# A change to a kernel

A Trainium2 kernel in raw Bass. Each change is traced through the code before it is run; then its result is given, and at the end why.

## The inputs

From the reference program:

~~~python
kernel_name = 'mk_lm_tower_d2_tok_ids1024_r4_b787ae'
~~~

The reference program's inputs, by name, type and shape:

~~~text
x: int32 [16, 128]
mask_BS_i1_0: int32 [16, 128]
itok_BS_0_511: int32 [16, 128]
L0_tok_word_emb: float32 [30522, 256]
L0_tok_pos_emb: float32 [128, 256]
L0_tok_type_emb: float32 [2, 256]
L0_tok_ln_gamma: float32 [256]
L0_tok_ln_beta: float32 [256]
L0_attn_Wq: float32 [256, 256]
L0_attn_bq: float32 [256]
L0_attn_Wk: float32 [256, 256]
L0_attn_bk: float32 [256]
L0_attn_Wv: float32 [256, 256]
L0_attn_bv: float32 [256]
L0_attn_Wo: float32 [256, 256]
L0_attn_bo: float32 [256]
L0_attn_Wfc: float32 [256, 256]
L0_attn_bfc: float32 [256]
L0_attn_proj: float32 [44, 16]
L0_ffn_prototypes: float32 [32, 256]
L0_ffn_B: float32 [32, 16, 256]
L0_ffn_A: float32 [32, 256, 16]
L0_ffn_bias: float32 [32, 256]
L0_ffn_temp: float32 []
L1_attn_Wq: float32 [256, 256]
L1_attn_Wk: float32 [256, 256]
L1_attn_Wv: float32 [256, 256]
L1_attn_Wo: float32 [256, 256]
L1_ffn_W1: float32 [1024, 256]
L1_ffn_b1: float32 [1024]
L1_ffn_W2: float32 [256, 1024]
L1_ffn_b2: float32 [256]
~~~

## The kernel

This version passes the check below. Parts that the changes do not touch are left out, as marked.

~~~python
from contextlib import ExitStack
import numpy as np
import concourse.bass as bass
from concourse import mybir
ALU = mybir.AluOpType
ACT = mybir.ActivationFunctionType
F32 = mybir.dt.float32
F16 = mybir.dt.float16
BF16 = mybir.dt.bfloat16
I32 = mybir.dt.int32
U32 = mybir.dt.uint32
AX_X = mybir.AxisListType.X
P = 128
D = 256
KC = D // P
TILES = 16
H = 16
DH = D // H
M = 44
HP = H // 2
MP = 2 * M
VA = DH + 1
PROTO = 32
RANK = 16
R2 = PROTO * RANK
F1 = 1024
FC = F1 // P
VOCAB, POS, TYPES = 30522, 128, 2
FEATURE_EPS = 1e-4
EMB_EPS, LN_EPS, QUANT_EPS = 1e-12, 1e-5, 1e-5
HIDDEN_SCORE = -1e30
SLOT = 64
PARTS = 3 * DH
KEYS = H * SLOT + DH
SPLIT_W = KEYS + H * SLOT
WS = 256.0
SKEW = {"E": -1, "P": 0, "F": 1, "R": 2, "M": 3}
FIRST_STEP, LAST_STEP = -1, TILES - 1 + SKEW["M"]
LOOP_FROM, LOOP_TO = SKEW["M"] + 1, TILES - 2
class Step:
    def __init__(self, i):
        self.i = i
        self.static = isinstance(i, int)
        self.first = self.static and i == FIRST_STEP
    def has(self, stage):
        return not self.static or 0 <= self.i - SKEW[stage] < TILES
    def tile(self, stage):
        return self.i - SKEW[stage]
    def before(self, stage):
        t = self.i - SKEW[stage]
        return min(max(t, 0), TILES) if self.static else t
    def after(self, stage):
        return self.before(stage) + (1 if self.has(stage) else 0)
    def next_gather(self):
        return not self.static or 0 <= self.i + 2 < TILES
def wait(eng, sem, count):
    if not (isinstance(count, int) and count <= 0):
        eng.wait_ge(sem, count)
def program(nc, A, out):
    with ExitStack() as ctx:
        def sb(name, shape, dt=F32):
            return ctx.enter_context(nc.sbuf_tensor(name, shape, dt))
        def sem(name):
            return ctx.enter_context(nc.semaphore(name))
        PS = ctx.enter_context(nc.psum_tensor("PS", [P, 8, 512], F32))
# ... lines 66 to 80 left out
        proj = sb("proj", [P, 8 * M])
        half_sq = sb("half_sq", [P, KC, H])
        ones = sb("ones", [P, P])
        ident = sb("ident", [P, P])
        ident_b = sb("ident_b", [P, P], BF16)
        ident_h = sb("ident_h", [P, P], F16)
        head_row = sb("head_row", [H, H, P], F16)
        pair_mask = sb("pair_mask", [MP, HP, 2 * VA])
        protoT = sb("protoT", [P, KC, PROTO])
        protoT2 = sb("protoT2", [P, KC, PROTO])
        proto_sq = sb("proto_sq", [P, KC, PROTO])
        p2 = sb("p2", [1, PROTO])
        fbT = sb("fbT", [P, KC, R2])
# ... lines 94 to 108 left out
        SPLITS = {"wqkT": (wqkT, 2 * D), "wvT": (wvT, D), "fbT": (fbT, R2), "protoT2": (protoT2, PROTO),
                  "rwqk": (rwqk, 2 * D), "rwv": (rwv, D)}
        whi = {k: sb(f"{k}_hi", [P, KC, n], F16) for k, (_, n) in SPLITS.items()}
        wlo = {k: sb(f"{k}_lo", [P, KC, n], F16) for k, (_, n) in SPLITS.items()}
        w1 = sb("w1", [P, KC * F1])
        w2 = sb("w2", [P, FC * D])
        wneg = sb("wneg", [P, F1])
        w1q = sb("w1q", [P, KC, F1], F16)
        w2q = sb("w2q", [P, FC, D], F16)
        absum = sb("absum", [P, 2])
        thr = sb("thr", [P, 4])
# ... lines 120 to 122 left out
        def slots(o):
            return split[:, 0:2 * H * SLOT].rearrange("p (h s) -> p h s", s=SLOT)[:, :, o:o + DH]
        def h_of(t):
            return hres[:, bass.ds(t, 1), :].rearrange("p a n -> p (a n)")
# ... lines 127 to 131 left out
        LNS = ("E", "P", "F", "R", "M")
# ... lines 133 to 135 left out
        xn = {x: sb(f"xn{x}", [P, D]) for x in "PFRM"}
        xhi = {x: sb(f"xhi{x}", [P, KC, P], F16) for x in "PFRM"}
        xlo = {x: sb(f"xlo{x}", [P, KC, P], F16) for x in "PFRM"}
        qkT = sb("qkT", [P, 4, P])
        sqT = sb("sqT", [P, 4, P])
# ... lines 141 to 175 left out
        rot = sb("rot", [P, 2 * H, DH])
        split = sb("split", [P, SPLIT_W], F16)
        vhi = sb("vhi", [P, H, VA], F16)
        vlo = sb("vlo", [P, H, VA], F16)
        rT = sb("rT", [P, 2 * H // 2, P], F16)
        negmax = sb("negmax", [P, H], F16)
        negmaxT = sb("negmaxT", [H, P], F16)
        phi = sb("phi", [P, 4, 4, P], F16)
        pfull = sb("pfull", [P, 4, 4, P])
        plo = sb("plo", [P, 4, 4, P], F16)
        rden = sb("rden", [P, H])
        rout = sb("rout", [P, D])
        roT = sb("roT", [P, KC, P])
        mh = sb("mh", [P, FC, P])
        mhi = sb("mhi", [P, FC, P], F16)
        mlo = sb("mlo", [P, FC, P], F16)
        hb = sb("hb", [P, D])
        outb = sb("outb", [P, D])
# ... lines 194 to 217 left out
        rv_ps = sem("rv_ps"); vhi_ok = sem("vhi_ok"); vlo_ok = sem("vlo_ok"); rT_ps = sem("rT_ps")
        rqT_ok = sem("rqT_ok"); rkT_ok = sem("rkT_ok"); rothi_ok = sem("rothi_ok"); rotlo_ok = sem("rotlo_ok")
        s1_ps = sem("s1_ps"); rmax_ok = sem("rmax_ok"); nmT_ps = sem("nmT_ps"); nmT_ok = sem("nmT_ok")
        s2_ps = sem("s2_ps"); phi_ok = sem("phi_ok"); plo_ok = sem("plo_ok"); pv_ps = sem("pv_ps"); ro_ok = sem("ro_ok")
        roT_ps = sem("roT_ps"); roT_ok = sem("roT_ok"); wo_ps = sem("wo_ps"); hR_ok = sem("hR_ok")
        xlo_ok = {x: sem(f"xlo_ok_{x}") for x in "PFRM"}; whi_ok = sem("whi_ok"); wlo_ok = sem("wlo_ok")
        m_ps = sem("m_ps"); mh_ok = sem("mh_ok"); mlo_ok = sem("mlo_ok"); hb_ok = sem("hb_ok")
        y2_ps = sem("y2_ps"); out_ok = sem("out_ok"); stored = sem("stored")
        N_LOAD = {"E": 2, "P": 8, "F": 5, "R": 5, "M": 4}
        G_CONST, V_CONST = 14, 9
        block = ctx.enter_context(nc.Block())
        @block.sync
        def _(sp):
            def get(x, dst, src):
                sp.dma_start(dst, src).then_inc(load[x], 16)
# ... lines 233 to 265 left out
        def _(g):
            def held(sem_, count):
                wait(g, sem_, count)
                g.sem_inc(g_held, 1)
            tables = (A["word"], A["pos"], A["type"])
            def gather(t):
                held(idx_ok, t)
                g.tensor_copy(idx[:, :].unsqueeze(2), ids[:, :, bass.ds(t, 1)]).then_inc(idx_ok, 1)
                held(idx_ok, t + 1)
                for k in range(3):
                    g.indirect_dma_start(emb[:, k, :], None, tables[k],
                                         bass.IndirectOffsetOnAxis(idx[:, k:k + 1], 0)).then_inc(gathered, 16)
# ... lines 278 to 286 left out
            g.wait_ge(g_const, 10)
            g.affine_select(out=ident[:, :], in_=ident[:, :], compare_op=ALU.not_equal, fill=1.0, base=0,
                            pattern=[[-1, P]], channel_multiplier=1).then_inc(g_const, 1)
            g.affine_select(out=half_sq[:, :, :], in_=half_sq[:, :, :], compare_op=ALU.is_ge, fill=0.0, base=0,
                            pattern=[[P, KC], [-DH, H]], channel_multiplier=1).then_inc(g_const, 1)
            g.affine_select(out=mask_f[:, 0, :], in_=mask_f[:, 0, :], compare_op=ALU.is_ge, fill=HIDDEN_SCORE,
                            base=0, pattern=[[-1, P]], channel_multiplier=1).then_inc(g_const, 1)
            g.affine_select(out=mask_f[:, 1, :], in_=mask_f[:, 1, :], compare_op=ALU.is_ge, fill=HIDDEN_SCORE,
                            base=0, pattern=[[1, P]], channel_multiplier=-1).then_inc(g_const, 1)
            g.affine_select(out=pair_mask[:, :, 0:VA], in_=pair_mask[:, :, 0:VA], compare_op=ALU.is_ge, fill=0.0,
                            base=M - 1, pattern=[[0, HP], [0, VA]], channel_multiplier=-1).then_inc(g_const, 1)
            g.affine_select(out=pair_mask[:, :, VA:], in_=pair_mask[:, :, VA:], compare_op=ALU.is_ge, fill=0.0,
                            base=-M, pattern=[[0, HP], [0, VA]], channel_multiplier=1).then_inc(g_const, 1)
            g.wait_ge(g_const, 16)
            g.affine_select(out=half_sq[:, :, :], in_=half_sq[:, :, :], compare_op=ALU.is_ge, fill=0.0, base=DH - 1,
                            pattern=[[-P, KC], [DH, H]], channel_multiplier=-1).then_inc(g_const, 1)
            g.wait_ge(load["E"], 16 * N_LOAD["E"])
            def ln_power(x, t, eps_col):
                wait(g, ln_v[x], 3 * t + 2)
                g.tensor_tensor(rstd[x][:, 0:1], mv[x][:, 1:2], consts[:, eps_col:eps_col + 1], ALU.add)\
                    .then_inc(ln_g[x], 1)
                wait(g, ln_g[x], 2 * t + 1)
                g.tensor_tensor(rstd[x][:, 1:2], rstd[x][:, 0:1], consts[:, 0:1], ALU.pow).then_inc(ln_g[x], 1)
            def step(s):
                if s.has("R"):
                    t = s.tile("R")
                    wait(g, rope_ok, 3 * t + 3)
                    wait(g, rothi_ok, 3 * t)
                    g.tensor_tensor(rot[:, :, :].rearrange("p h d -> p (h d)"), rc[:, :], rs[:, :], ALU.add)\
                        .then_inc(rot_ok, 1)
                if s.has("E"):
                    t = s.tile("E")
                    wait(g, gathered, 48 * t + 48)
                    g.tensor_tensor(esum1[:, :], emb[:, 0, :], emb[:, 1, :], ALU.add).then_inc(e_sum, 1)
                    wait(g, e_sum, 2 * t + 1)
                    g.tensor_tensor(esum[:, :], esum1[:, :], emb[:, 2, :], ALU.add).then_inc(e_sum, 1)
                if s.has("R"):
                    t = s.tile("R")
                    wait(g, rothi_ok, 3 * t + 1)
                    g.tensor_tensor(slots(32), rot[:, :, :], slots(16), ALU.subtract).then_inc(rotlo_ok, 1)
                if s.has("M"):
                    t = s.tile("M")
                    if s.static and t == 0:
                        g.wait_ge(load["M"], 16 * N_LOAD["M"])
                    wait(g, hR_ok, t + 1)
                    wait(g, out_ok, t)
                    g.tensor_tensor(hb[:, :], h_of(t), b2[:, :], ALU.add).then_inc(hb_ok, 1)
                    wait(g, mh_ok, 2 * t + 2)
                    wait(g, y2_ps, t)
                    g.tensor_tensor(mlo[:, :, :], mh[:, :, :], mhi[:, :, :], ALU.subtract).then_inc(mlo_ok, 1)
                if s.has("F"):
                    t = s.tile("F")
                    wait(g, near_ok, t + 1)
                    g.tensor_tensor(dist[:, :], near[:, :], halves[:, :], ALU.pow).then_inc(dist_ok, 1)
                if s.has("E"):
                    t = s.tile("E")
                    ln_power("E", t, 1)
                    wait(g, ln_v["E"], 3 * t + 3)
                    g.tensor_tensor(escaled[:, :], ehat[:, :], gamma[:, :], ALU.mult).then_inc(e_out, 1)
                    wait(g, e_out, 2 * t + 1)
                    g.tensor_tensor(h_of(t), escaled[:, :], beta[:, :], ALU.add).then_inc(e_out, 1)
                if s.has("E"):
                    t = s.tile("E")
                    if s.first:
                        ln_power("P", t, 2)
                    if s.next_gather():
                        gather(t + 1)
                    if not s.first:
                        ln_power("P", t, 2)
                if s.has("F"):
                    ln_power("R", s.tile("F"), 2)
                if s.has("P"):
                    ln_power("F", s.tile("P"), 2)
                if s.has("R"):
                    ln_power("M", s.tile("R"), 2)
# ... lines 362 to 368 left out
        def _(v):
            def held(sem_, count):
                wait(v, sem_, count)
                v.sem_inc(v_held, 1)
            def bc(ap, shape):
                return ap.to_broadcast(shape)
# ... lines 375 to 383 left out
            def norm_sums(x, t, src, sem_, count):
                held(sem_, count)
                v.bn_stats(stats[x][:, :], src).then_inc(ln_v[x], 1)
            def norm_join(x, t):
                held(ln_v[x], 3 * t + 1)
                v.bn_aggr(mv[x][:, :], stats[x][:, :]).then_inc(ln_v[x], 1)
            def norm_stats(x, t, src, sem_, count):
                norm_sums(x, t, src, sem_, count)
                norm_join(x, t)
            def norm_apply(x, t, src, dst):
                wait(v, ln_g[x], 2 * t + 2)
                v.tensor_scalar(dst, src, mv[x][:, 0:1], rstd[x][:, 1:2], ALU.subtract, ALU.mult)\
                    .then_inc(ln_v[x], 1)
            def td(bank):
                return PS[:, bank:bank + 2, 0:8 * M].rearrange("p b (h m) -> p b h m", m=M)
            def heads(tile_):
                return tile_[:, :].rearrange("p (b h m) -> p b h m", b=2, m=M)
            def per_head(ap):
                return bc(ap.rearrange("p (b h) -> p b h", b=2).unsqueeze(3), [P, 2, 8, M])
            def setup_p():
                v.wait_ge(proj_in, 16 * 8)
                v.tensor_scalar(proj[:, :], proj[:, :], 0.5, None, ALU.mult).then_inc(s_const, 1)
                v.memset(va[:, :, :], 1.0).then_inc(s_const, 1)
                v.wait_ge(s_const, 2)
                v.wait_ge(wof_ps, 3)
                v.tensor_copy(wof[:, :, :], PS[:, 4:6, 0:D]).then_inc(wof_ok, 1)
                v.wait_ge(load["P"], 16 * N_LOAD["P"])
                v.tensor_tensor(bof[:, :], PS[:, 6, 0:D], bfc[:, :], ALU.add).then_inc(wof_ok, 1)
                v.wait_ge(wof_ok, 2)
            def split_weights(name, n):
                v.wait_ge(whi_ok, n)
                v.scalar_tensor_tensor(out=wlo[name][:, :, :], in0=SPLITS[name][0][:, :, :], scalar=WS,
                                       in1=whi[name][:, :, :], op0=ALU.mult, op1=ALU.subtract).then_inc(wlo_ok, 1)
# ... lines 417 to 429 left out
                v.wait_ge(p2_ok, 7)
                v.wait_ge(p2_ps, 1)
                v.tensor_scalar(p2[:, :], PS[0:1, 6, 0:PROTO], -WS, None, ALU.mult).then_inc(p2_ok, 1)
                split_weights("fbT", 3)
                split_weights("protoT2", 4)
            def setup_constants():
                v.memset(split[:, :], 0.0).then_inc(tern_abs, 1)
                v.memset(vhi[:, :, :], 1.0).then_inc(tern_abs, 1)
                v.memset(vlo[:, :, :], 0.0).then_inc(tern_abs, 1)
            def setup_masks():
                v.wait_ge(g_const, 17)
                v.tensor_copy(ident_b[:, :], ident[:, :]).then_inc(tern_abs, 1)
                v.tensor_copy(ident_h[:, :], ident[:, :]).then_inc(tern_abs, 1)
                v.tensor_copy(head_row[:, :, :], bc(ident[0:H, 0:H].unsqueeze(2), [H, H, P])).then_inc(tern_abs, 1)
                v.tensor_copy(mask_qk[:, :, :], bc(mask_f[:, 0:1, :], [P, 4, P])).then_inc(tern_abs, 1)
                v.tensor_copy(mask_kq[:, :, :], bc(mask_f[:, 1:2, :], [P, 4, P])).then_inc(tern_abs, 1)
            def setup_r():
                v.wait_ge(load["R"], 16 * N_LOAD["R"])
                for table in (rope_cos, rope_sin):
                    v.tensor_scalar(table[:, 0:D], table[:, 0:D], 0.25 / WS, None, ALU.mult).then_inc(tern_abs, 1)
                    v.tensor_scalar(table[:, D:], table[:, D:], 1.0 / WS, None, ALU.mult).then_inc(tern_abs, 1)
            def abs_sum(k, w):
                v.wait_ge(load["M"], 16 * N_LOAD["M"])
                v.tensor_reduce(absum[:, k:k + 1], w[:, :], AX_X, ALU.add, apply_absolute_value=True)\
                    .then_inc(tern_abs, 1)
            def thresholds():
                v.wait_ge(tern_ps, 1)
                v.tensor_scalar(thr[:, 0:2], PS[:, 6, 0:2], 1.0 / (D * F1), QUANT_EPS, ALU.mult, ALU.add)\
                    .then_inc(tern, 1)
                v.wait_ge(tern, 1)
                v.tensor_scalar(thr[:, 2:4], thr[:, 0:2], -0.5, None, ALU.mult).then_inc(tern, 1)
                v.wait_ge(tern, 2)
                v.tensor_scalar(thr[:, 0:2], thr[:, 0:2], 0.5, None, ALU.mult).then_inc(tern, 1)
                v.wait_ge(tern, 3)
            def quantise(k, half):
                w, q = ((w1, w1q), (w2, w2q))[k]
                o, n = half * F1, 3 + 4 * k + 2 * half
                v.wait_ge(tern, n)
                v.tensor_scalar(wneg[:, :], w[:, o:o + F1], thr[:, 2 + k:3 + k], None, ALU.is_lt).then_inc(tern, 1)
                v.wait_ge(tern, n + 1)
                v.scalar_tensor_tensor(out=q[:, :, :].rearrange("p c n -> p (c n)")[:, o:o + F1], in0=w[:, o:o + F1],
                                       scalar=thr[:, k:k + 1], in1=wneg[:, :], op0=ALU.is_gt, op1=ALU.subtract)\
                    .then_inc(tern, 1)
            def setup_between(step_, place):
                if step_ == 1:
                    if place == 0:
                        setup_r()
                    elif place == 1:
                        split_weights("rwqk", 5)
                    elif place == 2:
                        split_weights("rwv", 6)
                    else:
                        abs_sum(place - 3, (w1, w2)[place - 3])
                elif step_ == 2 and place != 2:
                    quantise(*{0: (0, 0), 1: (0, 1), 3: (1, 0), 4: (1, 1)}[place])
            def x_lo(x, t, bank):
                wait(v, xT_ok[x], t + 1)
                v.tensor_tensor(xlo[x][:, :, :], PS[:, bank, 0:D].rearrange("p (c n) -> p c n", c=KC),
                                xhi[x][:, :, :], ALU.subtract).then_inc(xlo_ok[x], 1)
            def by_head(ap):
                return ap.rearrange("p (h d) -> p h d", d=DH)
            def step(s):
                if s.has("M"):
                    t = s.tile("M")
                    wait(v, xT_ps["M"], t)
                    norm_apply("M", t, h_of(t), xn["M"][:, :])
                if s.has("P"):
                    t = s.tile("P")
# ... lines 498 to 503 left out
                if s.has("R"):
                    t = s.tile("R")
# ... lines 506 to 508 left out
                if s.has("M"):
                    x_lo("M", s.tile("M"), 1)
# ... lines 511 to 516 left out
                if s.has("F"):
                    x_lo("F", s.tile("F"), 5)
                if s.has("R"):
                    t = s.tile("R")
# ... lines 521 to 524 left out
                if s.has("P"):
                    t = s.tile("P")
                    wait(v, v_ps, t + 1)
                    wait(v, ctx_ps, t)
                    v.scalar_tensor_tensor(out=va[:, :, 0:DH], in0=by_head(PS[:, 7, 0:D]), scalar=1.0 / WS,
                                           in1=by_head(bv[:, :]), op0=ALU.mult, op1=ALU.add).then_inc(v_ok, 1)
                if s.static:
                    setup_between(s.i, 0)
                if s.has("P"):
                    t = s.tile("P")
                    wait(v, tdk_ps, t + 1)
                    v.tensor_reduce(kmx[:, :].rearrange("p (b h) -> p b h", b=2), td(4), AX_X, ALU.max)\
                        .then_inc(kmx_ok, 1)
                if s.static:
                    setup_between(s.i, 1)
                if s.has("E"):
                    t = s.tile("E")
                    norm_stats("E", t, esum[:, :], e_sum, 2 * t + 2)
                if s.has("P"):
                    t = s.tile("P")
# ... lines 545 to 549 left out
                if s.has("F"):
                    t = s.tile("F")
# ... lines 552 to 555 left out
                if s.has("R"):
                    t = s.tile("R")
                    wait(v, rT_ps, t + 1)
                    wait(v, s2_ps, t)
                    v.tensor_copy(rT[:, 0:HP, :].rearrange("p c n -> p (c n)"), PS[:, 0, :].bitcast(F16))\
                        .then_inc(rqT_ok, 1)
                if s.has("F"):
                    t = s.tile("F")
# ... lines 564 to 571 left out
                if s.has("P"):
                    t = s.tile("P")
                    wait(v, kb_ok, t + 1)
                    wait(v, ke_ok, t)
                    v.tensor_tensor(heads(kd), td(4), per_head(kb[:, 0:H]), ALU.subtract).then_inc(kd_ok, 1)
                if s.static:
                    setup_between(s.i, 2)
                if s.has("R"):
                    t = s.tile("R")
                    wait(v, s1_ps, t + 1)
                    wait(v, nmT_ps, t)
                    v.tensor_reduce(negmax[:, :].rearrange("p (c j) -> p j c", j=4),
                                    PS[:, 0:4, :].rearrange("p j (c k) -> p j c k", c=4), AX_X, ALU.max,
                                    negate=True).then_inc(rmax_ok, 1)
                if s.has("E"):
                    t = s.tile("E")
                    norm_apply("E", t, esum[:, :], ehat[:, :])
                if s.has("F"):
                    t = s.tile("F")
# ... lines 591 to 593 left out
                if s.has("P"):
                    t = s.tile("P")
# ... lines 596 to 602 left out
                    v.tensor_tensor(heads(qd), td(4), per_head(qb[:, :]), ALU.subtract).then_inc(qd_ok, 1)
                if s.static:
                    setup_between(s.i, 3)
                if s.has("F"):
                    t = s.tile("F")
# ... lines 608 to 624 left out
                if s.has("M"):
                    t = s.tile("M")
                    wait(v, y2_ps, t + 1)
                    wait(v, hb_ok, t + 1)
                    wait(v, stored, 16 * t)
                    v.tensor_tensor(outb[:, :], PS[:, 6, 0:D], hb[:, :], ALU.add).then_inc(out_ok, 1)
                if s.has("E"):
                    t = s.tile("E")
                    norm_stats("P", t, h_of(t), e_out, 2 * t + 2)
                if s.has("F"):
                    t = s.tile("F")
# ... lines 636 to 638 left out
                if s.has("E"):
                    t = s.tile("E")
                    wait(v, xT_ps["P"], t)
                    norm_apply("P", t, h_of(t), xn["P"][:, :])
                if s.has("P"):
                    t = s.tile("P")
                    wait(v, ctx_ps, t + 1)
                    wait(v, o_ps, t)
                    v.tensor_tensor(ctxt[:, :, :], PS[0:MP, 6, 0:H * VA].rearrange("p (a b) -> p a b", a=HP),
                                    pair_mask[:, :, :], ALU.mult).then_inc(ctx_ok, 1)
                if s.static:
                    setup_between(s.i, 4)
                if s.has("R"):
                    t = s.tile("R")
# ... lines 653 to 656 left out
                if s.has("F"):
                    t = s.tile("F")
                    wait(v, hgT_ps, 2 * t + 2)
                    v.tensor_copy(gT[:, :], PS[0:PROTO, 6, 0:P]).then_inc(hgT_ok, 1)
                if s.has("R"):
                    t = s.tile("R")
# ... lines 663 to 666 left out
                if s.has("P"):
                    t = s.tile("P")
# ... lines 669 to 675 left out
                if s.has("F"):
                    t = s.tile("F")
# ... lines 678 to 680 left out
                if s.has("R"):
                    t = s.tile("R")
# ... lines 683 to 689 left out
                if s.has("F"):
                    t = s.tile("F")
                    norm_stats("R", t, h_of(t), hF_ok, t + 1)
                if s.has("F"):
                    t = s.tile("F")
                    wait(v, xT_ps["R"], t)
                    norm_apply("R", t, h_of(t), xn["R"][:, :])
                if s.has("E"):
                    t = s.tile("E")
                    wait(v, v_ps, t)
                    x_lo("P", t, 0)
                if s.has("P"):
                    t = s.tile("P")
# ... lines 703 to 707 left out
                if s.has("F"):
                    t = s.tile("F")
                    wait(v, rv_ps, t)
                    x_lo("R", t, 1)
                if s.has("R"):
                    t = s.tile("R")
                    wait(v, wo_ps, t + 1)
                    v.tensor_tensor(h_of(t), PS[:, 5, 0:D], h_of(t), ALU.add).then_inc(hR_ok, 1)
                if s.has("P"):
                    t = s.tile("P")
                    norm_sums("F", t, h_of(t), hP_ok, 2 * t + 2)
                if s.has("R"):
                    t = s.tile("R")
                    norm_sums("M", t, h_of(t), hR_ok, t + 1)
                if s.has("P"):
                    norm_join("F", s.tile("P"))
                if s.has("R"):
                    norm_join("M", s.tile("R"))
                if s.has("P"):
                    t = s.tile("P")
# ... lines 728 to 748 left out
        def _(a):
            def copy(dst, src, bias=0.0):
                return a.activation(dst, src, ACT.Identity if bias else ACT.Copy, bias=bias)
            def x_hi(x, t, bank, reader):
                wait(a, xT_ps[x], t + 1)
                wait(a, reader, t)
                copy(xhi[x][:, :, :], PS[:, bank, 0:D].rearrange("p (c n) -> p c n", c=KC)).then_inc(xT_ok[x], 1)
            def split_weights(name):
                a.activation(whi[name][:, :, :], SPLITS[name][0][:, :, :], ACT.Copy, scale=WS).then_inc(whi_ok, 1)
            def step(s):
                if s.has("F"):
                    x_hi("F", s.tile("F"), 5, proto_ps)
                if s.has("R"):
                    t = s.tile("R")
                    wait(a, rv_ps, t + 1)
                    wait(a, pv_ps, t)
                    if s.static:
                        a.wait_ge(tern_abs, 2)
                    a.activation(vhi[:, :, 0:DH], PS[:, 0, 0:D].rearrange("p (h d) -> p h d", d=DH), ACT.Copy,
                                 scale=1.0 / WS).then_inc(vhi_ok, 1)
                if s.has("M"):
                    x_hi("M", s.tile("M"), 1, m_ps)
                if s.has("P"):
                    t = s.tile("P")
# ... lines 773 to 775 left out
                if s.has("R"):
                    t = s.tile("R")
# ... lines 778 to 783 left out
                if s.has("F"):
                    t = s.tile("F")
# ... lines 786 to 789 left out
                if s.has("M"):
                    t = s.tile("M")
                    wait(a, m_ps, t + 1)
                    wait(a, mlo_ok, t)
                    for m in range(FC):
                        last = a.activation(mh[:, m, :], PS[:, 2 + m // 4, m % 4 * P:(m % 4 + 1) * P], ACT.Relu,
                                            bias=b1[:, m:m + 1])
                    last.then_inc(mh_ok, 1)
                    wait(a, mh_ok, 2 * t + 1)
                    wait(a, y2_ps, t)
                    copy(mhi[:, :, :], mh[:, :, :]).then_inc(mh_ok, 1)
                if s.has("R"):
                    t = s.tile("R")
                    wait(a, rT_ps, t + 1)
                    wait(a, s2_ps, t)
                    copy(rT[:, HP:, :].rearrange("p c n -> p (c n)"), PS[:, 1, :].bitcast(F16)).then_inc(rkT_ok, 1)
                if s.has("P"):
                    t = s.tile("P")
# ... lines 808 to 817 left out
                if s.has("R"):
                    t = s.tile("R")
                    wait(a, nmT_ps, t + 1)
                    wait(a, s2_ps, t)
                    copy(negmaxT[:, :], PS[0:H, 0, 0:P // 2].bitcast(F16)).then_inc(nmT_ok, 1)
                if s.has("F"):
                    t = s.tile("F")
# ... lines 825 to 827 left out
                if s.has("P"):
                    t = s.tile("P")
# ... lines 830 to 832 left out
                if s.has("R"):
                    t = s.tile("R")
# ... lines 835 to 842 left out
                if s.has("P"):
                    t = s.tile("P")
# ... lines 845 to 848 left out
                if s.has("P"):
                    t = s.tile("P")
# ... lines 851 to 853 left out
                if s.has("E"):
                    x_hi("P", s.tile("E"), 0, v_ps)
                if s.has("R"):
                    t = s.tile("R")
# ... lines 858 to 860 left out
                if s.has("F"):
                    x_hi("R", s.tile("F"), 1, rv_ps)
# ... lines 863 to 883 left out
        def _(pe):
            def transpose2(bank, x):
                for c in range(KC):
                    last = pe.transpose(PS[:, bank, c * P:(c + 1) * P], x[:, c * P:(c + 1) * P], ident[:, :])
                return last
            def token_major(dst, x, w):
                for c in range(KC):
                    last = pe.matmul(dst, x[:, c, :], w[:, c, :], start=(c == 0), stop=(c == KC - 1))
                return last
            def split_product(dst, x, w, first=True, last_=True):
                n = 0
                for c in range(KC):
                    for xp, wp in ((xhi, whi), (xhi, wlo), (xlo, whi)):
                        last = pe.matmul(dst, xp[x][:, c, :], wp[w][:, c, :], start=(first and n == 0),
                                         stop=(last_ and n == 3 * KC - 1))
                        n += 1
                return last
            def masks(banks, mask):
                for j in banks:
                    pe.matmul(PS[:, j, :], ident_b[:, :], mask[:, :, :].rearrange("p c k -> p (c k)"),
                              start=True, stop=False, skip_group_check=True)
            def features(bank, c0):
                for c in range(KC):
                    last = pe.matmul(PS[:, bank + c, 0:8 * M], qkT[:, c0 + c, :], proj[:, :], start=True, stop=True)
                return last
            def step(s):
                E_, P_, F_, R_, M_ = (s.has(x) for x in "EPFRM")
                e, p, f, r, m = (s.tile(x) for x in "EPFRM")
                if P_:
                    wait(pe, xT_ok["P"], p + 1)
                    wait(pe, xlo_ok["P"], p + 1)
                    wait(pe, oT_ok, p)
                    wait(pe, hF_ok, s.before("F"))
                    for j in range(4):
                        n = 0
                        for c in range(KC):
# ... lines 920 to 938 left out
                if M_:
                    wait(pe, ln_v["M"], 3 * m + 3)
                    wait(pe, xlo_ok["R"], s.before("F"))
                    wait(pe, phi_ok, 4 * s.before("R"))
                    transpose2(1, xn["M"]).then_inc(xT_ps["M"], 1)
                if P_:
                    wait(pe, qk_ok, p + 1)
                    split_product(PS[:, 7, 0:D], "P", "wvT").then_inc(v_ps, 1)
                if M_:
                    if s.static:
                        pe.wait_ge(tern, 11)
                    wait(pe, xT_ok["M"], m + 1)
                    wait(pe, xlo_ok["M"], m + 1)
                    wait(pe, phi_ok, 4 * s.before("R"))
                    for j in range(FC):
                        n = 0
                        for part in (xhi, xlo):
                            for c in range(KC):
# ... lines 957 to 959 left out
                                n += 1
                    last.then_inc(m_ps, 1)
                if P_:
                    wait(pe, rope_ok, 3 * s.after("R"))
# ... lines 964 to 968 left out
                    wait(pe, xT_ok["F"], f + 1)
                    wait(pe, xlo_ok["F"], f + 1)
                    wait(pe, v_ok, s.after("P"))
                    wait(pe, hF_ok, f)
                    split_product(PS[:, 7, :], "F", "fbT").then_inc(fh_ps, 1)
                if P_:
                    wait(pe, kmx_ok, p + 1)
                    wait(pe, hP_ok, 2 * p)
                    pe.transpose(PS[0:H, 6, 0:P], kmx[:, :], ident[:, :]).then_inc(kmxT_ps, 1)
                if R_:
                    wait(pe, rothi_ok, 3 * r + 3)
                    wait(pe, rotlo_ok, r + 1)
                    wait(pe, vlo_ok, r + 1)
                    wait(pe, xT_ok["M"], s.after("M"))
                    wait(pe, xlo_ok["M"], s.after("M"))
                    for base, bank in ((0, 0), (KEYS, 1)):
                        for c in range(HP):
                            last = pe.transpose(PS[:, bank, c * P // 2:(c + 1) * P // 2].bitcast(F16),
                                                split[:, base + c * P:base + (c + 1) * P], ident_h[:, :])
                    last.then_inc(rT_ps, 1)
                if F_:
                    wait(pe, kdiag_ok, 2 * s.after("P"))
                    wait(pe, hgT_ok, 2 * f)
                    split_product(PS[:, 6, 0:PROTO], "F", "protoT2", last_=False)
                    pe.matmul(PS[:, 6, 0:PROTO], ones[0:1, :], p2[0:1, :], start=False, stop=True)\
                        .then_inc(proto_ps, 1)
                if R_:
                    wait(pe, mh_ok, 2 * s.before("M") + (1 if M_ else 0))
                    masks((2, 3), mask_qk)
                if P_:
                    wait(pe, sq_ok, p + 1)
                    wait(pe, kdiag_ok, 2 * p + 2)
                    wait(pe, d2_ok, s.after("F"))
                    for c in range(KC):
                        pe.matmul(PS[:, 6, 0:H], sqT[:, 2 + c, :], half_sq[:, c, :], start=(c == 0), stop=False)
                    pe.matmul(PS[:, 6, 0:H], ones[0:H, :], kdiag[:, :], start=False, stop=True)
                    for c in range(KC):
                        last = pe.matmul(PS[:, 6, H:2 * H], sqT[:, c, :], half_sq[:, c, :],
                                         start=(c == 0), stop=(c == KC - 1))
                    last.then_inc(kb_ps, 1)
                if R_:
                    wait(pe, rqT_ok, r + 1)
                    wait(pe, rkT_ok, r + 1)
                    masks((0, 1), mask_qk)
                    for h in range(H):
                        o = SLOT * (h % 2)
                        last = pe.matmul(PS[:, h % 4, h // 4 * P:(h // 4 + 1) * P], rT[o:o + PARTS, h // 2, :],
                                         rT[o:o + PARTS, HP + h // 2, :], start=False, stop=True,
                                         skip_group_check=True)
                    last.then_inc(s1_ps, 1)
                if M_:
                    wait(pe, mlo_ok, m + 1)
                    wait(pe, kb_ok, s.after("P"))
                    wait(pe, d2_ok, s.after("F"))
                    for part in (mhi, mlo):
                        for j in range(FC):
                            last = pe.matmul(PS[:, 6, 0:D], part[:, j, :], w2q[:, j, :],
                                             start=(part is mhi and j == 0), stop=(part is mlo and j == FC - 1))
                    last.then_inc(y2_ps, 1)
                if P_:
                    wait(pe, kd_ok, p + 1)
                    features(4, 0).then_inc(tdq_ps, 1)
                if R_:
                    wait(pe, rmax_ok, r + 1)
                    pe.transpose(PS[0:H, 0, 0:P // 2].bitcast(F16), negmax[:, :], ident_h[:, :]).then_inc(nmT_ps, 1)
                    for j in (1, 2, 3, 0):
                        if j == 0:
                            wait(pe, nmT_ok, r + 1)
                        masks((j,), mask_kq)
                        for c in range(4):
                            h = 4 * c + j
                            o = SLOT * (h % 2)
                            pe.matmul(PS[:, j, c * P:(c + 1) * P], rT[o:o + PARTS, HP + h // 2, :],
                                      rT[o:o + PARTS, h // 2, :], start=False, stop=False, skip_group_check=True)
                    for h in range(H):
                        last = pe.matmul(PS[:, h % 4, h // 4 * P:(h // 4 + 1) * P], head_row[:, h, :], negmaxT[:, :],
                                         start=False, stop=True, skip_group_check=True)
                    last.then_inc(s2_ps, 1)
                if P_:
                    wait(pe, qe_ok, p + 1)
                    for j in range(HP):
                        last = pe.transpose(PS[0:MP, 4 + j // 4, j % 4 * P:(j % 4 + 1) * P],
                                            qe[:, j * MP:(j + 1) * MP], ident[:, :])
                    last.then_inc(qp_ps, 1)
                if F_:
                    wait(pe, hg_ok, f + 1)
                    for c in range(R2 // P):
                        last = pe.transpose(PS[:, 7, c * P:(c + 1) * P], hg[:, c * P:(c + 1) * P], ident[:, :])
                    last.then_inc(hgT_ps, 1)
                if P_:
                    wait(pe, kp_ok, p + 1)
                    wait(pe, v_ok, p + 1)
                    wait(pe, d2_ok, s.after("F"))
                    wait(pe, hgT_ok, 2 * s.before("F"))
                    wait(pe, out_ok, s.after("M"))
                    wait(pe, kb_ok, p + 1)
                    for j in range(HP):
                        last = pe.matmul(PS[0:MP, 6, 2 * VA * j:2 * VA * (j + 1)],
                                         kp[:, j * MP:(j + 1) * MP],
                                         va[:, 2 * j:2 * j + 2, :].rearrange("p h d -> p (h d)"), start=True, stop=True)
                    last.then_inc(ctx_ps, 1)
                if F_:
                    wait(pe, hgT_ok, 2 * f + 1)
                    for c in range(R2 // P):
                        pe.matmul(PS[:, 7, 0:D], hgT[:, c, :], faT[:, c, :], start=(c == 0), stop=False)
                    wait(pe, ctx_ok, s.after("P"))
                    wait(pe, out_ok, s.after("M"))
                    pe.transpose(PS[0:PROTO, 6, 0:P], hg[:, R2:], ident[:, :]).then_inc(hgT_ps, 1)
                if P_:
                    wait(pe, qp_ok, p + 1)
                    wait(pe, ctx_ok, p + 1)
                    for j in range(HP):
                        last = pe.matmul(PS[:, 4, 2 * VA * j:2 * VA * (j + 1)], qp[:, j, :], ctxt[:, j, :],
                                         start=True, stop=True)
                    last.then_inc(o_ps, 1)
                if F_:
                    wait(pe, hgT_ok, 2 * f + 2)
                    pe.matmul(PS[:, 7, 0:D], gT[:, :], fbias[:, :], start=False, stop=True).then_inc(y_ps, 1)
                if R_:
                    wait(pe, qp_ok, s.after("P"))
                    wait(pe, vlo_ok, r + 1)
                    for j in range(4):
                        wait(pe, plo_ok, 2 * r + 1 + j // 2)
                        for c in range(4):
                            h = 4 * c + j
                            o = PS[:, 5, VA * h:VA * (h + 1)]
                            pe.matmul(o, phi[:, j, c, :], vhi[:, h, :], start=True, stop=False)
                            pe.matmul(o, phi[:, j, c, :], vlo[:, h, :], start=False, stop=False)
                            last = pe.matmul(o, plo[:, j, c, :], vhi[:, h, :], start=False, stop=True)
                    last.then_inc(pv_ps, 1)
                if P_:
                    wait(pe, o_ok, 2 * p + 2)
                    wait(pe, phi_ok, 4 * s.after("R"))
                    wait(pe, xlo_ok["M"], s.after("M"))
                    wait(pe, xlo_ok["R"], s.before("F"))
                    transpose2(1, onorm).then_inc(oT_ps, 1)
                if E_:
                    wait(pe, ln_v["P"], 3 * e + 3)
                    wait(pe, phi_ok, 4 * s.after("R"))
                    transpose2(0, xn["P"]).then_inc(xT_ps["P"], 1)
                if R_:
                    wait(pe, ro_ok, 2 * r + 2)
                    wait(pe, o_ok, 2 * s.after("P"))
                    transpose2(4, rout).then_inc(roT_ps, 1)
                if P_:
                    wait(pe, oT_ok, p + 1)
                    wait(pe, ctx_ok, p + 1)
                    wait(pe, hgT_ok, 2 * s.after("F"))
                    token_major(PS[:, 6, 0:D], oT, wof).then_inc(of_ps, 1)
                if F_:
                    wait(pe, ln_v["R"], 3 * f + 3)
                    wait(pe, phi_ok, 4 * s.after("R"))
                    transpose2(1, xn["R"]).then_inc(xT_ps["R"], 1)
                if R_:
                    wait(pe, roT_ok, r + 1)
                    wait(pe, ro_ok, 2 * r + 2)
                    token_major(PS[:, 5, 0:D], roT, rwo).then_inc(wo_ps, 1)
            pe.wait_ge(g_const, 17)
            pe.wait_ge(load["P"], 16 * N_LOAD["P"])
            for i in range(KC):
                for c in range(KC):
                    last = pe.matmul(PS[:, 4 + i, 0:D], wo[:, c, i * P:(i + 1) * P], wfcT[:, c, :],
                                     start=(c == 0), stop=(c == KC - 1))
                last.then_inc(wof_ps, 1)
# ... lines 1133 to 1135 left out
            last.then_inc(wof_ps, 1)
            step(Step(-1))
            pe.wait_ge(wof_ok, 2)
            pe.wait_ge(s_const, 2)
            pe.wait_ge(wlo_ok, 2)
            step(Step(0))
            pe.wait_ge(p2_ok, 2)
            pe.wait_ge(hP_ok, 2)
            for c in range(KC):
                last = pe.matmul(PS[0:1, 6, 0:PROTO], ones[:, 0:1], proto_sq[:, c, :],
                                 start=(c == 0), stop=(c == KC - 1))
            last.then_inc(p2_ps, 1)
            pe.wait_ge(p2_ok, 8)
            pe.wait_ge(wlo_ok, 4)
            step(Step(1))
            pe.wait_ge(tern_abs, 14)
            pe.wait_ge(hP_ok, 4)
            pe.wait_ge(hgT_ok, 2)
            pe.wait_ge(wlo_ok, 6)
            pe.matmul(PS[:, 6, 0:2], ones[:, :], absum[:, :], start=True, stop=True).then_inc(tern_ps, 1)
            pe.wait_ge(tern, 1)
            for i in range(2, LOOP_FROM):
# ... lines 1158 to 1162 left out
def rotary_tables():
    inv = (np.float32(1.0) / np.power(np.float32(10000.0), np.arange(0, DH, 2, dtype=np.float32) / np.float32(DH)))
    theta = np.arange(P, dtype=np.float32)[:, None] * inv.astype(np.float32)[None, :]
    cos, sin = np.cos(theta).astype(np.float32), np.sin(theta).astype(np.float32)
    signed = np.stack([-sin, sin], axis=-1).reshape(P, DH)
    return np.tile(np.repeat(cos, 2, axis=-1), (1, 2 * H)), np.tile(signed, (1, 2 * H))
def kernel(**inputs):
# ... lines 1170 to 1172 left out
    def cols(x, n):
        return x.reshape(n, P).T
# ... lines 1175 to 1192 left out
    for name, x in laid.items():
        x = np.ascontiguousarray(x)
        arrays[f"in_{name}"] = x
        aps[name] = nc.dram_tensor(f"in_{name}", x.shape, mybir.dt.from_np(x.dtype), kind="ExternalInput").ap()
    out = nc.dram_tensor("out_0", (TILES, P, D), F32, kind="ExternalOutput").ap()
# ... lines 1198 to 1201 left out
~~~

## The check

Each version is built for the chip and then run in the instruction-level simulator with its race detector on. The run must end, and the outputs must be finite and agree with the reference within bounds. A version can fail by a data race, a semaphore race, a deadlock, NaN or inf, wrong values, a read of memory that it has not written, or a refusal by the build. The simulator fills memory that was never written with NaN and refuses most reads of bytes that still belong to an earlier tile. The race detector takes semaphore waits and drains, with what follows from them, as order. Queue order serves between TensorE's matmuls and transposes, except in the row-tile case below; on another engine it does not order a compute instruction's write after an earlier compute instruction's read, whatever the distance. It also counts as data races, when nothing orders them, two engines on one PSUM bank and 32-partition quadrant, reads included; two matmuls from different row tiles of one tiling mode into one bank and quadrant; and two Pool instructions in which different Q7 cores both read or both write the same 16 partitions, the cores being counted from each operand's start partition. A wait on an engine's compute instruction covers its earlier compute instructions. Most reads of SBUF or PSUM bytes last written under another tensor's name are refused, padding included.

## Change 1, to the kernel above

~~~diff
--- before.py
+++ after.py
@@ -84,6 +84,8 @@
         ident = sb("ident", [P, P])
         ident_b = sb("ident_b", [P, P], BF16)
         ident_h = sb("ident_h", [P, P], F16)
+        idle_w = sb("idle_w", [P, P], F16)
+        idle_x = sb("idle_x", [P, 240], F16)
         head_row = sb("head_row", [H, H, P], F16)
         pair_mask = sb("pair_mask", [MP, HP, 2 * VA])
         protoT = sb("protoT", [P, KC, PROTO])
@@ -221,7 +223,7 @@
         s2_ps = sem("s2_ps"); phi_ok = sem("phi_ok"); plo_ok = sem("plo_ok"); pv_ps = sem("pv_ps"); ro_ok = sem("ro_ok")
         roT_ps = sem("roT_ps"); roT_ok = sem("roT_ok"); wo_ps = sem("wo_ps"); hR_ok = sem("hR_ok")
         xlo_ok = {x: sem(f"xlo_ok_{x}") for x in "PFRM"}; whi_ok = sem("whi_ok"); wlo_ok = sem("wlo_ok")
-        m_ps = sem("m_ps"); mh_ok = sem("mh_ok"); mlo_ok = sem("mlo_ok"); hb_ok = sem("hb_ok")
+        idle_ok = sem("idle_ok"); m_ps = sem("m_ps"); mh_ok = sem("mh_ok"); mlo_ok = sem("mlo_ok"); hb_ok = sem("hb_ok")
         y2_ps = sem("y2_ps"); out_ok = sem("out_ok"); stored = sem("stored")
         N_LOAD = {"E": 2, "P": 8, "F": 5, "R": 5, "M": 4}
         G_CONST, V_CONST = 14, 9
@@ -433,6 +435,8 @@
                 split_weights("fbT", 3)
                 split_weights("protoT2", 4)
             def setup_constants():
+                v.memset(idle_w[:, :], 0.0).then_inc(idle_ok, 1)
+                v.memset(idle_x[:, :], 0.0).then_inc(idle_ok, 1)
                 v.memset(split[:, :], 0.0).then_inc(tern_abs, 1)
                 v.memset(vhi[:, :, :], 1.0).then_inc(tern_abs, 1)
                 v.memset(vlo[:, :, :], 0.0).then_inc(tern_abs, 1)
@@ -906,10 +910,17 @@
                 for c in range(KC):
                     last = pe.matmul(PS[:, bank + c, 0:8 * M], qkT[:, c0 + c, :], proj[:, :], start=True, stop=True)
                 return last
+            def idle(n):
+                for _ in range(n):
+                    pe.matmul(PS[:, 6, 272:512], idle_w[:, :], idle_x[:, :], start=True, stop=True,
+                              skip_group_check=True)
             def step(s):
                 E_, P_, F_, R_, M_ = (s.has(x) for x in "EPFRM")
+                fill = s.static and (s.i <= 1 or s.i >= 17)
                 e, p, f, r, m = (s.tile(x) for x in "EPFRM")
                 if P_:
+                    if fill:
+                        idle(12)
                     wait(pe, xT_ok["P"], p + 1)
                     wait(pe, xlo_ok["P"], p + 1)
                     wait(pe, oT_ok, p)
@@ -942,11 +953,15 @@
                     wait(pe, phi_ok, 4 * s.before("R"))
                     transpose2(1, xn["M"]).then_inc(xT_ps["M"], 1)
                 if P_:
+                    if fill:
+                        idle(5)
                     wait(pe, qk_ok, p + 1)
                     split_product(PS[:, 7, 0:D], "P", "wvT").then_inc(v_ps, 1)
                 if M_:
                     if s.static:
                         pe.wait_ge(tern, 11)
+                    if fill:
+                        idle(5)
                     wait(pe, xT_ok["M"], m + 1)
                     wait(pe, xlo_ok["M"], m + 1)
                     wait(pe, phi_ok, 4 * s.before("R"))
@@ -972,10 +987,14 @@
                     wait(pe, hF_ok, f)
                     split_product(PS[:, 7, :], "F", "fbT").then_inc(fh_ps, 1)
                 if P_:
+                    if fill:
+                        idle(7)
                     wait(pe, kmx_ok, p + 1)
                     wait(pe, hP_ok, 2 * p)
                     pe.transpose(PS[0:H, 6, 0:P], kmx[:, :], ident[:, :]).then_inc(kmxT_ps, 1)
                 if R_:
+                    if fill:
+                        idle(8)
                     wait(pe, rothi_ok, 3 * r + 3)
                     wait(pe, rotlo_ok, r + 1)
                     wait(pe, vlo_ok, r + 1)
@@ -996,6 +1015,8 @@
                     wait(pe, mh_ok, 2 * s.before("M") + (1 if M_ else 0))
                     masks((2, 3), mask_qk)
                 if P_:
+                    if fill:
+                        idle(9)
                     wait(pe, sq_ok, p + 1)
                     wait(pe, kdiag_ok, 2 * p + 2)
                     wait(pe, d2_ok, s.after("F"))
@@ -1007,6 +1028,8 @@
                                          start=(c == 0), stop=(c == KC - 1))
                     last.then_inc(kb_ps, 1)
                 if R_:
+                    if fill:
+                        idle(7)
                     wait(pe, rqT_ok, r + 1)
                     wait(pe, rkT_ok, r + 1)
                     masks((0, 1), mask_qk)
@@ -1026,9 +1049,13 @@
                                              start=(part is mhi and j == 0), stop=(part is mlo and j == FC - 1))
                     last.then_inc(y2_ps, 1)
                 if P_:
+                    if fill:
+                        idle(8)
                     wait(pe, kd_ok, p + 1)
                     features(4, 0).then_inc(tdq_ps, 1)
                 if R_:
+                    if fill:
+                        idle(5)
                     wait(pe, rmax_ok, r + 1)
                     pe.transpose(PS[0:H, 0, 0:P // 2].bitcast(F16), negmax[:, :], ident_h[:, :]).then_inc(nmT_ps, 1)
                     for j in (1, 2, 3, 0):
@@ -1045,6 +1072,8 @@
                                          start=False, stop=True, skip_group_check=True)
                     last.then_inc(s2_ps, 1)
                 if P_:
+                    if fill:
+                        idle(20)
                     wait(pe, qe_ok, p + 1)
                     for j in range(HP):
                         last = pe.transpose(PS[0:MP, 4 + j // 4, j % 4 * P:(j % 4 + 1) * P],
@@ -1056,6 +1085,8 @@
                         last = pe.transpose(PS[:, 7, c * P:(c + 1) * P], hg[:, c * P:(c + 1) * P], ident[:, :])
                     last.then_inc(hgT_ps, 1)
                 if P_:
+                    if fill:
+                        idle(3)
                     wait(pe, kp_ok, p + 1)
                     wait(pe, v_ok, p + 1)
                     wait(pe, d2_ok, s.after("F"))
@@ -1075,6 +1106,8 @@
                     wait(pe, out_ok, s.after("M"))
                     pe.transpose(PS[0:PROTO, 6, 0:P], hg[:, R2:], ident[:, :]).then_inc(hgT_ps, 1)
                 if P_:
+                    if fill:
+                        idle(5)
                     wait(pe, qp_ok, p + 1)
                     wait(pe, ctx_ok, p + 1)
                     for j in range(HP):
@@ -1088,6 +1121,8 @@
                     wait(pe, qp_ok, s.after("P"))
                     wait(pe, vlo_ok, r + 1)
                     for j in range(4):
+                        if fill:
+                            idle(20 if j == 0 else 6 if j == 2 else 0)
                         wait(pe, plo_ok, 2 * r + 1 + j // 2)
                         for c in range(4):
                             h = 4 * c + j
@@ -1097,20 +1132,28 @@
                             last = pe.matmul(o, plo[:, j, c, :], vhi[:, h, :], start=False, stop=True)
                     last.then_inc(pv_ps, 1)
                 if P_:
+                    if fill:
+                        idle(7)
                     wait(pe, o_ok, 2 * p + 2)
                     wait(pe, phi_ok, 4 * s.after("R"))
                     wait(pe, xlo_ok["M"], s.after("M"))
                     wait(pe, xlo_ok["R"], s.before("F"))
                     transpose2(1, onorm).then_inc(oT_ps, 1)
                 if E_:
+                    if s.first:
+                        idle(16)
                     wait(pe, ln_v["P"], 3 * e + 3)
                     wait(pe, phi_ok, 4 * s.after("R"))
                     transpose2(0, xn["P"]).then_inc(xT_ps["P"], 1)
                 if R_:
+                    if fill:
+                        idle(5)
                     wait(pe, ro_ok, 2 * r + 2)
                     wait(pe, o_ok, 2 * s.after("P"))
                     transpose2(4, rout).then_inc(roT_ps, 1)
                 if P_:
+                    if fill:
+                        idle(3)
                     wait(pe, oT_ok, p + 1)
                     wait(pe, ctx_ok, p + 1)
                     wait(pe, hgT_ok, 2 * s.after("F"))
@@ -1120,9 +1163,13 @@
                     wait(pe, phi_ok, 4 * s.after("R"))
                     transpose2(1, xn["R"]).then_inc(xT_ps["R"], 1)
                 if R_:
+                    if fill:
+                        idle(3)
                     wait(pe, roT_ok, r + 1)
                     wait(pe, ro_ok, 2 * r + 2)
                     token_major(PS[:, 5, 0:D], roT, rwo).then_inc(wo_ps, 1)
+            pe.wait_ge(idle_ok, 2)
+            idle(50)
             pe.wait_ge(g_const, 17)
             pe.wait_ge(load["P"], 16 * N_LOAD["P"])
             for i in range(KC):
@@ -1139,12 +1186,14 @@
             pe.wait_ge(s_const, 2)
             pe.wait_ge(wlo_ok, 2)
             step(Step(0))
+            idle(24)
             pe.wait_ge(p2_ok, 2)
             pe.wait_ge(hP_ok, 2)
             for c in range(KC):
                 last = pe.matmul(PS[0:1, 6, 0:PROTO], ones[:, 0:1], proto_sq[:, c, :],
                                  start=(c == 0), stop=(c == KC - 1))
             last.then_inc(p2_ps, 1)
+            idle(12)
             pe.wait_ge(p2_ok, 8)
             pe.wait_ge(wlo_ok, 4)
             step(Step(1))
~~~

### Trace

1. The diff, hunk by hunk.
- New SBUF tensors `idle_w` [128,128] fp16 and `idle_x` [128,240] fp16.
- New semaphore `idle_ok`.
- `setup_constants`: two VectorE memsets of those tensors, each +1 on `idle_ok`.
- New helper `idle(n)`: n matmuls into `PS[:, 6, 272:512]`, `start=True, stop=True`, no increment. `fill` is true for static steps with i ≤ 1 or i ≥ 17.
- `idle(...)` calls placed in front of the waits of many P, M and R groups in the TensorE `step`, one under `s.first` in the E group.
- Prologue: `pe.wait_ge(idle_ok, 2)` and `idle(50)`; `idle(24)` after `step(Step(0))`; `idle(12)` after the `p2_ps` group.

2. Are the new operands written before the first read? `pe.wait_ge(idle_ok, 2)` stands in front of `idle(50)`, the first idle matmul, and only the two memsets increment `idle_ok`. The value 2 means both have completed. Nothing rewrites the tensors. The call site of `setup_constants` is left out. The semaphore has one incrementing engine and one wait, so no ambiguous count arises.

3. Legality and space. lhsT [128,128] and rhs [128,240] are both fp16 in SBUF; the output is 240 fp32 columns, 272 to 511, inside bank 6. SBUF grows by 256 + 480 = 736 bytes per partition; the total cannot be formed, as allocations are left out.

4. Do the idle columns overlap data? Printed users of bank 6: `0:D` (256 columns), `0:PROTO`, `0:2*H`, `0:P`, `0:2`, and `0:H*VA` = 16 × 17 = 272. The largest ends at column 271, so no byte is shared. The check nevertheless counts two engines on one bank and quadrant as a race. The Trainium skill, "PSUM — Partial Sum Buffer", states that a different address in the same bank and quadrant still collides. Each idle matmul writes 128 partitions, so all four quadrants of bank 6. Every VectorE read of bank 6 must therefore be ordered against every idle matmul.

5. Written-bits. `start=True` clears the bits of all of bank 6. Does an idle call fall inside an open group there? The proto group (`split_product(... last_=False)` plus the `p2` matmul), the kb groups, the y2 group, the ctx matmuls and `token_major(PS[:, 6, 0:D], ...)` are each issued without an idle call between first and last matmul. The `idle(20/6)` calls inside the pv loop come between groups of bank 5; the open group in bank 7 is in another bank. Accumulation is unaffected.

6. Prologue, `idle(50)`. It precedes the wof matmuls. VectorE reads bank 6 in `setup_p` after `v.wait_ge(wof_ps, 3)`; the same page states that matmuls complete in program order, so that wait covers the 50 idle matmuls. Closed by that wait.

7. Step −1. Only E is active (`i - SKEW["E"]` = 0; P gives −1). TensorE issues the third `last.then_inc(wof_ps, 1)`, then `step(Step(-1))`, whose first TensorE instructions are `idle(16)`, placed before `wait(pe, ln_v["P"], 3 * e + 3)`. VectorE, released by `wof_ps` = 3, runs `v.tensor_copy(wof, PS[:, 4:6, 0:D])` and then `v.tensor_tensor(bof[:, :], PS[:, 6, 0:D], bfc[:, :], ALU.add).then_inc(wof_ok, 1)`. Is that read ordered against `idle(16)`? TensorE's wait for it, `pe.wait_ge(wof_ok, 2)`, comes after `step(Step(-1))`, so the idle matmuls are not after the read. For the read to be after the idle matmuls, VectorE would need a wait on a later TensorE increment; the first is `xT_ps["P"]` = 1. In VectorE's step −1, `x_lo("P", t, 0)` waits on `xT_ok["P"]` = 1, which ScalarE raises after `xT_ps["P"]` = 1. So the pair is ordered if `setup_p` is called after VectorE's step −1, and unordered if before. That call site is left out; this place stays open.

8. Step 0, tile 0 of P, `fill` true. `idle(12)` at the top follows `pe.wait_ge(wof_ok, 2)`, which covers the `bof` read. `idle(5)` and `idle(7)` follow with no new producer in bank 6. Then `pe.transpose(PS[0:H, 6, 0:P], kmx, ident).then_inc(kmxT_ps, 1)`. F and R are inactive, so the next TensorE instructions are `idle(9)`, in front of `wait(pe, kdiag_ok, 2 * p + 2)`. The reader of the transposed maxima is in lines left out; the wait that guarded the next bank 6 write now stands behind nine writes to bank 6, quadrant 0 included.

9. The same step, a fully printed case. The ctx matmuls write `PS[0:MP, 6, 34j:34(j+1)]`, j = 0 to 7, and `last.then_inc(ctx_ps, 1)` makes `ctx_ps` = 1. The F group is skipped in step 0. Next on TensorE: `idle(5)`, then `wait(pe, qp_ok, 1)`, `wait(pe, ctx_ok, 1)`. On VectorE: `wait(v, ctx_ps, t + 1)`, `wait(v, o_ps, t)` (0, dropped), then `v.tensor_tensor(ctxt, PS[0:MP, 6, 0:H * VA]..., pair_mask, ALU.mult).then_inc(ctx_ok, 1)`, reading partitions 0 to 87, quadrants 0 to 2.
- Idle after the read? The only wait on `ctx_ok` comes after `idle(5)`; no wait lies between the ctx matmuls and it.
- Read after idle? `idle` carries no increment. The next TensorE increment is `o_ps`, which itself follows `wait(pe, ctx_ok, 1)`, so no wait in the omitted lines can place the read behind these matmuls without a deadlock.
The TensorE write and the VectorE read share bank 6, quadrants 0 to 2, with no order either way.

10. Remaining places. After `kb_ps` in step 0, `idle(8)` precedes `wait(pe, kd_ok, p + 1)`, with the reader of the kb columns left out. `idle(24)` precedes `pe.wait_ge(hP_ok, 2)`, right after `of_ps`. `idle(12)` follows `p2_ps` and precedes `pe.wait_ge(p2_ok, 8)`, while VectorE runs `v.tensor_scalar(p2, PS[0:1, 6, 0:PROTO], ...)` after `v.wait_ge(p2_ps, 1)`: unordered, quadrant 0. In step 17 (R tile 15, M tile 14), `y2_ps` is followed by `idle(5)` before `wait(pe, rmax_ok, ...)`; VectorE's `outb` read of `PS[:, 6, 0:D]` comes after its `rmax_ok` instruction, so it is not ordered before those matmuls by that wait. Step 18 has only M; its `idle(5)` precedes the m group.

11. Deadlock. No wait was removed, and the one added wait depends on two memsets that carry no waits of their own in `setup_constants`. No cycle appears in the printed lines.

12. Weighing. Values, written-bits and initialisation are intact, and a build refusal is not indicated. The fault is the missing order between idle matmuls and VectorE reads of bank 6. The `bof` pair of step 7 is possible and earliest; the pairs of step 8 probably follow; the `ctxt` pair of step 9 and the `p2` pair of step 10 are unordered on every schedule from printed lines alone. The forecast is a data race, a PSUM bank conflict on bank 6, reported no later than step 0.

Verdict before the run: it fails with a data race (chance of passing: 3 in 100).

### Result

The version failed with a data race.

~~~text
PsumBankConflict: PSUM bank conflict (core 0): DVE READ(PS) and the earlier PE WRITE(PS) both use PSUM bank 6, partitions 0-31, and nothing orders them: the earlier instruction is PE instruction #140 and engine DVE is only synchronized with PE instructions through #131.
Prior Instruction I-2584 :  PE Matmult out=[dt.float32@PS_set+3344:[[4096, 128], [1, 240]]] in=[dt.float16@idle_x_set:[[240, 128], [1, 240]], dt.float16@idle_w_set:[[128, 128], [1, 128]]] start_tensor_calc=True stop_tensor_calc=True tile_size=(128, 128) tile_position=(0, 0) 
Current Instruction I-669 : DVE TensorReduce wait:S[kmxT_ps]>=1 out=[dt.float32@kmx_row_set:[[1, 16], [1, 1]]] in=[dt.float32@PS_set+3072:[[4096, 16], [1, 128]]] op=AluOpType.max axis=AxisListType.X  update:S[kdiag_ok]++1
~~~

## Trying a fix

Step 8 found this place. PE #132 to #140 are `idle(9)` behind the `kmxT_ps` transpose, #131, up to which DVE is synchronized. PE offset 3344 is 6 × 512 + 272; DVE reads from 3072, also bank 6. Steps 9 and 10 name further pairs of this kind. A repair needs a target bank that no other engine is reading. For the early fills bank 3 serves: its printed writers and readers belong to R and M, which begin in steps 2 and 3. For steps 17 and 18 bank 7 serves: P and F have ended, and `ln_v["R"]` in step 16 follows `hF_ok`.

~~~diff
--- before.py
+++ after.py
@@ -911,11 +911,13 @@
                     last = pe.matmul(PS[:, bank + c, 0:8 * M], qkT[:, c0 + c, :], proj[:, :], start=True, stop=True)
                 return last
+            idle_bank = [3]
             def idle(n):
                 for _ in range(n):
-                    pe.matmul(PS[:, 6, 272:512], idle_w[:, :], idle_x[:, :], start=True, stop=True,
+                    pe.matmul(PS[:, idle_bank[0], 272:512], idle_w[:, :], idle_x[:, :], start=True, stop=True,
                               skip_group_check=True)
             def step(s):
                 E_, P_, F_, R_, M_ = (s.has(x) for x in "EPFRM")
                 fill = s.static and (s.i <= 1 or s.i >= 17)
+                idle_bank[0] = 3 if s.static and s.i <= 1 else 7
                 e, p, f, r, m = (s.tile(x) for x in "EPFRM")
                 if P_:
~~~

Every idle matmul leaves bank 6, so the pairs at `kmxT_ps`, `ctx_ps`, `p2_ps` and `y2_ps` disappear. Later readers of bank 3 wait on later TensorE increments, and its groups in steps 2 and 3 start afresh. No wait, count or SBUF byte changes. The risk is a left-out P, F or setup line that uses bank 3, or a left-out reader of bank 7 not covered by `hF_ok`; the printed waits make both unlikely. Chance of passing: 89 in 100.

The patched version passed the check.

The run confirms that the early fills on bank 3 and those of steps 17 and 18 on bank 7 meet no unordered access; the patched version was not run on a chip. The patch cures the fault: it adds no wait and keeps every idle call in its place. The sentence before the patch that a repair "needs a target bank that no other engine is reading" is too strict: idle calls moved behind the waits on the readers would be ordered too, though they would no longer run ahead of those waits. It is also too narrow, since unordered writes by another engine to the target bank count as well. Its choice of banks rests partly on left-out lines, as the forecast says, and the two halves were not run separately.

## Why change 1 failed

The rule is in the check and in the Trainium skill, "PSUM — Partial Sum Buffer": two engines on one bank and quadrant must be ordered, even on disjoint columns. In the passing kernel `wait(pe, kdiag_ok, 2 * p + 2)` held back the next bank 6 write until the reduce had raised `kdiag_ok`; the idle matmuls stand in front of that wait.

A chip would be harmed when the accesses overlap in time: that page reports error 1004 and wrong reads (not run).

The trace in hindsight. Steps 4 and 8 decided the case. The reader in step 8 was in left-out lines; the message confirms it as a VectorE reduce. Step 12 ranked that pair only as probable and rested the verdict on steps 9 and 10, pairs of the same cause that the failing run did not report. Step 9's "only wait on `ctx_ok`" miscounts: in step 0 the `token_major` group waits on it too, also after `idle(5)`. On step 7's doubt: `pe.wait_ge(wof_ok, 2)` puts the `bof` read before step 0, `idle(16)` precedes step 0 in program order, and that pair was not reported, so `setup_p` likely follows VectorE's step −1. Step 8's "no new producer in bank 6" also spans left-out TensorE lines.

To carry over. When filler matmuls are placed in front of TensorE's waits, check the whole PSUM bank they write, not only the columns: any VectorE or ScalarE read or write of that bank and quadrant that an earlier increment releases is unordered against them, unless another wait orders the two.
